# A change to a kernel

A Trainium2 kernel in Tile for eight cores. Each change is traced through the code before it is run; then its result is given, and at the end why.

## The inputs

From the reference program:

~~~python
kernel_name = 'mk_macaron_d1_jaxref_r4_f051a0'
~~~

The reference program's inputs, by name, type and shape, before any split over the cores:

~~~text
L0_attn_x: bfloat16 [1, 2048, 512]
L0_attn_wq: bfloat16 [512, 512]
L0_attn_wk: bfloat16 [512, 128]
L0_attn_wv: bfloat16 [512, 128]
L0_attn_wo: bfloat16 [512, 512]
L0_ffn_router_w: bfloat16 [8, 512]
L0_ffn_w1: bfloat16 [8, 512, 256]
L0_ffn_w2: bfloat16 [8, 512, 256]
L0_ffn_w3: bfloat16 [8, 256, 512]
~~~

## The kernel

This version passes the check below.

~~~python
import math
import ml_dtypes
import numpy as np
from concourse import bass, mybir
F = mybir.dt.float32
B = mybir.dt.bfloat16
AF = mybir.ActivationFunctionType
AL = mybir.AluOpType
ENG = mybir.EngineType
T, D, QH, KVH, HD, G = 2048, 512, 16, 4, 32, 4
NE, DFF = 8, 256
NC_ = 8
TOK = T // NC_
P = 128
GROUPS = [list(range(8))]
EPS = 1e-5
def input_shard_spec():
    return {}
def _tables():
    freqs = 1.0 / 10000.0 ** (np.arange(0, HD, 2, dtype=np.float32) / HD)
    t = np.arange(T, dtype=np.float32)
    ang = t[:, None] * freqs[None, :]
    cos = np.tile(np.cos(ang), (1, 2))
    sin = np.tile(np.sin(ang), (1, 2))
    cs = np.zeros((NC_, P, 2 * TOK + 16), np.float32)
    for c in range(NC_):
        tok = 8 * np.arange(TOK) + c
        cs[c, :, :TOK] = np.tile(cos[tok].T, (4, 1))
        cs[c, :, TOK:2 * TOK] = np.tile(sin[tok].T, (4, 1))
        p = np.arange(P)
        tk = 8 * (p % 16) + p // 16
        tq = 8 * np.arange(16) + c
        cs[c, :, 2 * TOK:] = (tk[:, None] <= tq[None, :])
    rot = np.zeros((P, 2 * P), np.float32)
    rot[:, :P] = np.eye(P)
    for g in range(4):
        for d in range(16):
            rot[g * 32 + d + 16, P + g * 32 + d] = -1.0
            rot[g * 32 + d, P + g * 32 + d + 16] = 1.0
    bf = ml_dtypes.bfloat16
    return cs.astype(bf), rot.astype(bf)
def kernel(tc, ins, outs):
    nc = tc.nc
    out = outs[0]
    x = ins["L0_attn_x"]
    cs_np, rot_np = _tables()
    cs_d = nc.inline_tensor(cs_np, name="rope_mask_tables")
    rot_d = nc.inline_tensor(rot_np, name="rot_ident")
    pid = nc.sync.partition_id()
    from contextlib import ExitStack
    with ExitStack() as es:
        cst = es.enter_context(tc.sbuf_pool(name="cst", bufs=1))
        wk_ = es.enter_context(tc.sbuf_pool(name="wrk", bufs=2))
        ps = es.enter_context(tc.psum_pool(name="ps", bufs=1))
        xr = x[0].rearrange("(j r) d -> r j d", r=NC_)
        xin = [cst.tile([P, D], B, name=f"xin{t}") for t in range(2)]
        w1 = [cst.tile([P, 4, DFF], B, name=f"w1_{e}") for e in range(NE)]
        w2 = [cst.tile([P, 4, DFF], B, name=f"w2_{e}") for e in range(NE)]
        w3 = [cst.tile([P, 2, D], B, name=f"w3_{e}") for e in range(NE)]
        src = [(w1, "L0_ffn_w1"), (w2, "L0_ffn_w2"), (w3, "L0_ffn_w3")]
        def load_w(eng, i, e):
            tl, nm = src[i]
            eng.dma_start(out=tl[e][:], in_=ins[nm][e].rearrange("(k p) f -> p k f", p=P))
        ri = cst.tile([P, 2 * P], B, name="ri")
        rw = cst.tile([NE, D], B, name="rw")
        load_w(nc.scalar, 0, 0)
        nc.scalar.dma_start(out=ri[:], in_=rot_d[:, :])
        nc.scalar.dma_start(out=rw[:], in_=ins["L0_ffn_router_w"][:, :])
        for t in range(2):
            nc.sync.dma_start(out=xin[t][:], in_=xr[bass.ds(pid, 1), t * P:(t + 1) * P, :].rearrange("o p d -> (o p) d"))
        load_w(nc.sync, 1, 0)
        load_w(nc.sync, 2, 0)
        for e in range(1, NE):
            for i in range(3):
                load_w(nc.sync, i, e)
        wk = cst.tile([P, 4, P], B, name="wk")
        nc.sync.dma_start(out=wk[:], in_=ins["L0_attn_wk"].rearrange("(p k) f -> p k f", p=P))
        wv = cst.tile([P, 4, P], B, name="wv")
        nc.sync.dma_start(out=wv[:], in_=ins["L0_attn_wv"].rearrange("(p k) f -> p k f", p=P))
        cs = cst.tile([P, 2 * TOK + 16], B, name="cs")
        nc.sync.dma_start(out=cs[:], in_=cs_d[bass.ds(pid, 1), :, :].rearrange("o p d -> (o p) d"))
        wq = cst.tile([P, 4, D], B, name="wq")
        nc.sync.dma_start(out=wq[:], in_=ins["L0_attn_wq"].rearrange("(p k) f -> p k f", p=P))
        wo = cst.tile([P, 4, D], B, name="wo")
        nc.sync.dma_start(out=wo[:], in_=ins["L0_attn_wo"].rearrange("(k p) f -> p k f", p=P))
        es.enter_context(tc.manual_schedule(engines={ENG.PE, ENG.Activation, ENG.DVE, ENG.Pool}))
        ident = ri[:, 0:P]
        rotm = ri[:, P:2 * P]
        mtile = lambda name, shape=(P, 512), dt=F: ps.tile(list(shape), dt, name=name, tag="m", bufs=2)
        nhalf = cst.tile([P, 1], F, name="nhalf")
        nc.gpsimd.memset(nhalf[:], -0.5)
        t8 = []
        for t in range(2):
            q_ = cst.tile([P, 8], F, name=f"t8_{t}")
            nc.vector.memset(q_[:], 3.0e38)
            t8.append(q_)
        KT = [cst.tile([P, 8, NC_, 16], B, name=f"KT{t}") for t in range(2)]
        VA = [cst.tile([P, 8, KVH * (HD + 1)], B, name=f"VA{t}") for t in range(2)]
        ev = [cst.tile([P, NC_, D], B, name=f"ev{t}") for t in range(2)]
        cc = es.enter_context(tc.collective(
            replica_groups=GROUPS, shared_outs=[a[:] for a in KT + VA + ev], sems=4))
        scopy, vcopy = nc.scalar.copy, nc.vector.tensor_copy
        def ln_stats(src):
            st = wk_.tile([P, 6], F, name="st", tag="st")
            mv = wk_.tile([P, 2], F, name="mv", tag="mv")
            ve = wk_.tile([P, 1], F, name="ve", tag="ve")
            rs = wk_.tile([P, 1], F, name="rs", tag="rs")
            nc.vector.bn_stats(st[:], src)
            nc.vector.bn_aggr(mv[:], st[:])
            nc.vector.tensor_scalar_add(ve[:], mv[:, 1:2], EPS)
            nc.gpsimd.tensor_tensor(rs[:], ve[:], nhalf[:], op=AL.pow)
            return src, mv, rs
        def ln_norm(st):
            src, mv, rs = st
            xn = wk_.tile([P, D], B, name="xn", tag="xn")
            nc.vector.tensor_scalar(xn[:], src, mv[:, 0:1], rs[:], op0=AL.subtract, op1=AL.mult)
            return xn
        def transpose_to(dst, xn, eng, strided=False):
            tp = mtile("tp", (P, 4, P), B)
            for k in range(4):
                nc.tensor.transpose(tp[:, k, :], xn[:, k::4] if strided else xn[:, k * P:(k + 1) * P], ident)
            eng(dst, tp[:])
        def router_logits(t, xnT):
            lg = mtile("lg", (P, NE))
            for k in range(4):
                nc.tensor.matmul(lg[:], xnT[:, k, :], rwT[:, k, :], start=(k == 0), stop=(k == 3))
            l = wk_.tile([P, NE], F, name="l", tag="l")
            nc.vector.tensor_copy(l[:], lg[:])
            return l
        def router_weights(t, l):
            m8 = wk_.tile([P, 8], F, name="m8", tag="m8")
            nc.vector.max(m8[:], l[:])
            mid = wk_.tile([P, 1], F, name="mid", tag="mid")
            nc.vector.tensor_scalar(mid[:], m8[:, 0:1], m8[:, 1:2], -0.5, op0=AL.add, op1=AL.mult)
            th = wk_.tile([P, NE], F, name="th", tag="th")
            nc.scalar.activation(th[:], l[:], AF.Tanh, bias=mid[:], scale=1.0)
            nc.vector.tensor_copy(t8[t][:, 0:2], m8[:, 0:2])
            r = wk_.tile([P, NE], F, name="r", tag="r")
            nc.vector.match_replace(r[:], t8[t][:], l[:], -3.0e38)
            sel = wk_.tile([P, NE], F, name="sel", tag="sel")
            nc.vector.tensor_tensor(sel[:], r[:], l[:], op=AL.not_equal)
            c0 = wk_.tile([P, NE], F, name="c0", tag="c0")
            nc.vector.scalar_tensor_tensor(c0[:], th[:], 1.0, sel[:], op0=AL.add, op1=AL.mult)
            c = wk_.tile([P, NE], B, name="c", tag="c")
            nc.vector.tensor_scalar(c[:], c0[:], 0.25, None, op0=AL.mult)
            return c
        def router_bcast(c, cb, eng):
            for h in range(2):
                cp = mtile("cp", (P, 4, P))
                for e in range(4):
                    nc.tensor.matmul(cp[:, e, :], c[:, 4 * h + e:4 * h + e + 1].to_broadcast([P, P]), ident, start=True, stop=True)
                eng(cb[:, 4 * h:4 * h + 4, :], cp[:])
        done = {}
        class Expert:
            def __init__(self, e, xnT, cb, n, tag):
                self.e, self.xnT, self.cb, self.n = e, xnT, cb, n
                self.gv = ps.tile([P, 2, 2, n], F, name="gv", tag=tag, bufs=2)
            def mms(self, i, w):
                for f in range(2):
                    for k in range(4):
                        nc.tensor.matmul(self.gv[:, i, f, :], w[:, k, f * P:(f + 1) * P], self.xnT[:, k, :], start=(k == 0), stop=(k == 3))
            def project(self):
                n = self.n
                self.mms(0, w1[self.e])
                self.mms(1, w2[self.e])
                th = wk_.tile([P, 2, n], F, name="fth", tag=f"fth{n}")
                nc.scalar.activation(th[:], self.gv[:, 0], AF.Tanh, scale=0.5)
                self.u = wk_.tile([P, 2, n], B, name="fu", tag=f"fu{n}")
                nc.vector.scalar_tensor_tensor(self.u[:], th[:], 1.0, self.gv[:, 0], op0=AL.add, op1=AL.mult)
                return self
            def combine(self):
                n = self.n
                uc = wk_.tile([P, 2, n], B, name="fuc", tag=f"fuc{n}")
                nc.vector.tensor_mul(uc[:], self.u[:], self.cb.unsqueeze(1).to_broadcast([P, 2, n]))
                self.h = wk_.tile([P, 2, n], B, name="fh", tag=f"fh{n}", bufs=10 if n == P else 5)
                nc.vector.scalar_tensor_tensor(self.h[:], uc[:], 0.5, self.gv[:, 1], op0=AL.mult, op1=AL.mult)
                return self
            def all(self):
                return self.project().combine()
            def down(self, acc, o=0):
                e, i = self.e, done.setdefault(id(acc), [0, acc])
                for f in range(2):
                    nc.tensor.matmul(acc[:], self.h[:, f, o:o + P], w3[e][:, f, :], start=(i[0] == 0 and f == 0), stop=(i[0] == NE - 1 and f == 1))
                i[0] += 1
        def ptile(name, tag, bufs=2):
            return ps.tile([P, D], F, name=name, tag=tag, bufs=bufs)
        xnTj = cst.tile([P, 4, 2, P], B, name="xnTj")
        cbj = cst.tile([P, NE, 2, P], B, name="cbj")
        st = [ln_stats(xin[t][:]) for t in range(2)]
        xn = [ln_norm(s_) for s_ in st]
        rwT = cst.tile([P, 4, NE], B, name="rwT")
        rps = mtile("rps", (P, 4, NE), B)
        for k in range(4):
            nc.tensor.transpose(rps[:, k, :], rw[:, k * P:(k + 1) * P], ri[0:NE, 0:NE])
        nc.scalar.copy(rwT[:], rps[:])
        for t in range(2):
            transpose_to(xnTj[:, :, t, :], xn[t], scopy)
        pd = []
        for kb in range(8):
            t_ = cst.tile([P, 4, 4, P], B, name=f"pd{kb}")
            if kb:
                nc.gpsimd.memset(t_[:, :, :, 0:16 * kb], 0.0)
            pd.append(t_)
        vb = [cst.tile([P, KVH, HD + 1], B, name=f"vb{t}") for t in range(2)]
        for t in range(2):
            nc.gpsimd.memset(vb[t][:], 1.0)
        acc1 = [ptile(f"acc1{t}", "o") for t in range(2)]
        x1 = [cst.tile([P, D], F, name=f"x1_{t}") for t in range(2)]
        xnT2 = [cst.tile([P, 4, P], B, name=f"xnT2_{t}") for t in range(2)]
        NJ = 4
        xj = xnTj[:].rearrange("p k t n -> p k (t n)")
        ls = [router_logits(t, xnTj[:, :, t, :]) for t in range(2)]
        cw = [router_weights(t, ls[t]) for t in range(2)]
        joint = [Expert(e, xj, cbj[:, e].rearrange("p t n -> p (t n)"), 2 * P, "s").project() for e in range(2)]
        for t in range(2):
            router_bcast(cw[t], cbj[:, :, t, :], scopy)
        for ex in joint:
            ex.combine()
        for e in range(2, NJ):
            joint.append(Expert(e, xj, cbj[:, e].rearrange("p t n -> p (t n)"), 2 * P, "s").all())
            joint[e - 2].down(acc1[0])
        def solo(e, t):
            return Expert(e, xnTj[:, :, t, :], cbj[:, e, t, :], P, "s")
        def ln2_stats(t):
            nc.vector.tensor_add(x1[t][:], acc1[t][:], xin[t][:])
            return ln_norm(ln_stats(x1[t][:]))
        pend = [joint[-2], joint[-1]]
        for i, e in enumerate(range(NJ, NE)):
            pend.append(solo(e, 0).all())
            pend.pop(0).down(acc1[0])
            if i < 2:
                joint[i].down(acc1[1], P)
        b = [solo(NJ, 1).all()]
        pend.pop(0).down(acc1[0])
        pend.pop(0).down(acc1[0])
        wkr = cst.tile([P, 4, KVH, 2, HD // 2], B, name="wkr")
        wkv = wk[:].rearrange("p k (g i d) -> p k g i d", g=4, i=2)
        for k in range(4):
            nc.gpsimd.tensor_scalar_mul(wkr[:, k, :, 0, :], wkv[:, k, :, 1, :], -1.0)
            nc.gpsimd.tensor_copy(wkr[:, k, :, 1, :], wkv[:, k, :, 0, :])
        xnA = ln2_stats(0)
        wqp = cst.tile([P, 4, 4, KVH, HD], B, name="wqp")
        for k in range(4):
            nc.vector.tensor_copy(wqp[:, k, :, :, :], wq[:, k, :].rearrange("p (g h d) -> p h g d", g=4, h=4))
        kT = [cst.tile([P, P], B, name=f"kT{t}") for t in range(2)]
        qT = [cst.tile([P, 4, P], B, name=f"qT{t}") for t in range(2)]
        def cos_sin(t):
            return cs[:, t * P:(t + 1) * P], cs[:, TOK + t * P:TOK + (t + 1) * P]
        def kv(t):
            X = xnT2[t]
            cosb, sinb = cos_sin(t)
            pk = ps.tile([P, 3, P], F, name="pk", tag="m", bufs=2)
            for i in range(3):
                for k in range(4):
                    if i == 2:
                        nc.tensor.matmul(pk[:, 2, :], X[:, k, :], wv[:, k, :], start=(k == 0), stop=(k == 3))
                    else:
                        w = wk[:, k, :] if i == 0 else wkr[:, k].rearrange("p g i d -> p (g i d)")
                        nc.tensor.matmul(pk[:, i, :], w, X[:, k, :], start=(k == 0), stop=(k == 3))
            ka = wk_.tile([P, P], F, name="ka", tag="ka")
            kb_ = wk_.tile([P, P], F, name="kb", tag="kb")
            nc.scalar.copy(vb[t][:, :, 0:HD], pk[:, 2, :].rearrange("p (g d) -> p g d", g=4))
            nc.vector.tensor_mul(ka[:], pk[:, 0, :], cosb)
            nc.vector.tensor_mul(kb_[:], pk[:, 1, :], sinb)
            nc.vector.tensor_add(kT[t][:], ka[:], kb_[:])
            n = cc.remote_dma_broadcast_einops(KT[t][:], kT[t][:], remote_sem=cc.sems[t], repeat="R p (k j) -> S p k R j", sizes={"k": 8})
            n += cc.remote_dma_broadcast_einops(VA[t][:], vb[t][:].rearrange("p g d -> p (g d)"), remote_sem=cc.sems[t], repeat="R (k j) f -> S (R j) k f", sizes={"k": 8})
            cc.wait_inc(cc.sems[t], n, acquire=[KT[t][:], VA[t][:]])
        def q_proj(t, eng):
            X = xnT2[t]
            pq = ps.tile([P, 4, P], F, name="pq", tag="m", bufs=2)
            for h in range(4):
                for k in range(4):
                    nc.tensor.matmul(pq[:, h, :], wqp[:, k, h].rearrange("p g d -> p (g d)"), X[:, k, :], start=(k == 0), stop=(k == 3))
            qb = wk_.tile([P, 4, P], B, name="qb", tag="qb")
            eng(qb[:], pq[:])
            return qb
        def q_rope(t, qb):
            cosb, sinb = cos_sin(t)
            pr = ps.tile([P, 4, P], F, name="pr", tag="m", bufs=2)
            nc.tensor.matmul(pr[:], rotm, qb[:], start=True, stop=True)
            a = wk_.tile([P, 4, P], B, name="ra", tag="ra")
            b_ = wk_.tile([P, 4, P], B, name="rb", tag="rb")
            nc.vector.tensor_mul(a[:], qb[:], cosb.unsqueeze(1).to_broadcast([P, 4, P]))
            nc.vector.tensor_mul(b_[:], pr[:], sinb.unsqueeze(1).to_broadcast([P, 4, P]))
            nc.vector.tensor_add(qT[t][:], a[:], b_[:])
        b.append(solo(NJ + 1, 1).all())
        joint[2].down(acc1[1], P)
        b.append(solo(NJ + 2, 1).all())
        b[0].down(acc1[1])
        transpose_to(xnT2[0][:], xnA, scopy, strided=True)
        joint[3].down(acc1[1], P)
        b[1].down(acc1[1])
        kv(0)
        b.append(solo(NJ + 3, 1).all())
        qb = q_proj(0, scopy)
        b[2].down(acc1[1])
        q_rope(0, qb)
        b[3].down(acc1[1])
        xnB = ln2_stats(1)
        scale = 1.0 / math.sqrt(HD)
        mask = cs[:, 2 * TOK:2 * TOK + 16]
        osb = [cst.tile([P, D], B, name=f"osb{t}") for t in range(2)]
        x2 = [cst.tile([P, D], F, name=f"x2_{t}") for t in range(2)]
        xnT3 = [cst.tile([P, 4, P], B, name=f"xnT3_{t}") for t in range(2)]
        cb2 = [cst.tile([P, NE, P], B, name=f"cb2_{t}") for t in range(2)]
        def attention(t, extra):
            o = [ps.tile([P, 8, HD + 1], F, name=f"o{i}", tag="o", bufs=2) for i in range(2)]
            nkb = 8 * (t + 1)
            def scores(kb):
                lo = max(0, 16 * (kb - 8 * t))
                diag = kb >= 8 * t
                kt = KT[kb // 8]
                pt = pd[kb - 8 * t] if diag else wk_.tile([P, 4, 4, P], B, name="pt", tag="pt", bufs=4)
                for gp in range(2):
                    s = ps.tile([P, 2, 4, P], F, name="sc", tag="s", bufs=2)
                    for gi in range(2):
                        g = 2 * gp + gi
                        nc.tensor.matmul(
                            s[:, gi, :, lo:P],
                            kt[32 * g:32 * g + 32, kb % 8, :, :].rearrange("p r j -> p (r j)"),
                            qT[t][32 * g:32 * g + 32, :, lo:P],
                            start=True, stop=True, tile_position=(32 * g, 0))
                    nc.scalar.activation(pt[:, 2 * gp:2 * gp + 2, :, lo:P], s[:, :, :, lo:P], AF.Exp, scale=scale)
                if diag:
                    dg = pt[:, :, :, lo:lo + 16].rearrange("p g h j -> p (g h) j")
                    nc.gpsimd.tensor_mul(dg, dg, mask.unsqueeze(1).to_broadcast([P, 16, 16]))
                return pt
            def pv(kb, pt):
                for g in range(4):
                    for h in range(4):
                        hh = 4 * g + h
                        nc.tensor.matmul(o[hh // 8][:, hh % 8, :], pt[:, g, h, :], VA[kb // 8][:, kb % 8, g * (HD + 1):(g + 1) * (HD + 1)],
                                         start=(kb == 0 and hh % 8 == 0), stop=(kb == nkb - 1), skip_group_check=True)
            pts = []
            for kb in range(nkb):
                pts.append(scores(kb))
                extra(kb)
                if kb >= 2:
                    pv(kb - 2, pts[kb - 2])
            pv(nkb - 2, pts[nkb - 2])
            pv(nkb - 1, pts[nkb - 1])
            for i in range(2):
                rd = wk_.tile([P, 8, 1], F, name="rd", tag="rd")
                nc.vector.reciprocal(rd[:], o[i][:, :, HD:HD + 1])
                nc.vector.tensor_mul(osb[t][:, 256 * i:256 * i + 256].rearrange("p (h d) -> p h d", h=8), o[i][:, :, 0:HD], rd[:].to_broadcast([P, 8, HD]))
        def out_proj(t, eng):
            oT = wk_.tile([P, 4, P], B, name="oT", tag="oT")
            transpose_to(oT[:], osb[t], eng)
            return oT
        def out_proj2(t, oT):
            po = mtile("po")
            for k in range(4):
                nc.tensor.matmul(po[:], oT[:, k, :], wo[:, k, :], start=(k == 0), stop=(k == 3))
            nc.vector.tensor_add(x2[t][:], po[:], x1[t][:])
            return ln_norm(ln_stats(x2[t][:]))
        box = {}
        def extra_a(kb):
            if kb == 2:
                transpose_to(xnT2[1][:], xnB, vcopy, strided=True)
            elif kb == 3:
                kv(1)
            elif kb == 4:
                box["qb"] = q_proj(1, vcopy)
            elif kb == 5:
                q_rope(1, box["qb"])
        attention(0, extra_a)
        ha = []
        def extra_b(kb):
            if kb == 1:
                box["oT"] = out_proj(0, vcopy)
            elif kb == 2:
                box["xn"] = out_proj2(0, box["oT"])
            elif kb == 4:
                transpose_to(xnT3[0][:], box["xn"], vcopy)
            elif kb == 5:
                box["c"] = router_weights(0, router_logits(0, xnT3[0][:]))
                ha.append(Expert(0, xnT3[0][:], cb2[0][:, 0, :], P, "m").project())
            elif kb == 6:
                router_bcast(box["c"], cb2[0][:], vcopy)
                ha[0].combine()
            if 6 <= kb < 13:
                ha.append(Expert(kb - 5, xnT3[0][:], cb2[0][:, kb - 5, :], P, "m").all())
        attention(1, extra_b)
        yb = [cst.tile([P, D], B, name=f"yb{t}") for t in range(2)]
        ov = out[0].rearrange("(t p r) d -> t p r d", t=2, r=NC_)
        def finish(t, acc):
            nc.vector.tensor_add(yb[t][:], acc[:], x2[t][:])
            n = cc.remote_dma_broadcast_einops(ev[t][:], yb[t][:], remote_sem=cc.sems[2 + t], repeat="R p f -> S p R f")
            cc.wait_inc(cc.sems[2 + t], n, acquire=[ev[t][:]])
            nc.sync.dma_start(out=ov[t], in_=ev[t][:])
        accA = ptile("acc2a", "s")
        for e in range(3):
            ha[e].down(accA)
        oT = out_proj(1, scopy)
        for e in range(3, 4):
            ha[e].down(accA)
        xnB = out_proj2(1, oT)
        for e in range(4, NE):
            ha[e].down(accA)
        transpose_to(xnT3[1][:], xnB, scopy)
        finish(0, accA)
        cB = router_weights(1, router_logits(1, xnT3[1][:]))
        hb = []
        for e in range(2):
            hb.append(Expert(e, xnT3[1][:], cb2[1][:, e, :], P, "o").project())
        router_bcast(cB, cb2[1][:], scopy)
        for e in range(2):
            hb[e].combine()
        accB = ptile("acc2b", "m")
        for e in range(2, NE):
            hb.append(Expert(e, xnT3[1][:], cb2[1][:, e, :], P, "o").all())
            hb[e - 2].down(accB)
        hb[-2].down(accB)
        hb[-1].down(accB)
        finish(1, accB)
~~~

## The check

Each version is built for the chip and then run in the instruction-level simulator with its race detector on. The run must end, and the outputs must be finite and agree with the reference within bounds. A version can fail by a data race, a semaphore race, a deadlock, NaN or inf, wrong values, a read of memory that it has not written, or a refusal by the build. The simulator fills memory that was never written with NaN and refuses most reads of bytes that still belong to an earlier tile. Tile gives a tile its slot at its first write; tiles of one tag take their slots in the order in which the code first writes them, while other ready work may be reordered; a deadlock over slots is found when the kernel is built. The race detector takes semaphore waits and drains, with what follows from them, as order. Queue order serves between TensorE's matmuls and transposes, except in the row-tile case below; on another engine it does not order a compute instruction's write after an earlier compute instruction's read, whatever the distance. It also counts as data races, when nothing orders them, two engines on one PSUM bank and 32-partition quadrant, reads included; two matmuls from different row tiles of one tiling mode into one bank and quadrant; and two Pool instructions in which different Q7 cores both read or both write the same 16 partitions, the cores being counted from each operand's start partition. A wait on an engine's compute instruction covers its earlier compute instructions. Most reads of SBUF or PSUM bytes last written under another tensor's name are refused, padding included.

## Change 1, to the kernel above

~~~diff
--- before.py
+++ after.py
@@ -52,6 +52,8 @@
         cst = es.enter_context(tc.sbuf_pool(name="cst", bufs=1))
         wk_ = es.enter_context(tc.sbuf_pool(name="wrk", bufs=2))
         ps = es.enter_context(tc.psum_pool(name="ps", bufs=1))
+        es1 = ExitStack()
+        ps1 = es1.enter_context(tc.psum_pool(name="ps1", bufs=1))
         xr = x[0].rearrange("(j r) d -> r j d", r=NC_)
         xin = [cst.tile([P, D], B, name=f"xin{t}") for t in range(2)]
         w1 = [cst.tile([P, 4, DFF], B, name=f"w1_{e}") for e in range(NE)]
@@ -94,6 +96,11 @@
             q_ = cst.tile([P, 8], F, name=f"t8_{t}")
             nc.vector.memset(q_[:], 3.0e38)
             t8.append(q_)
+        warm = cst.tile([P, D], B, name="warm")
+        nc.vector.memset(warm[:], 0.0)
+        wps = mtile("wps")
+        for i in range(11):
+            nc.tensor.matmul(wps[:], warm[:, 0:P], warm[:], start=True, stop=True)
         KT = [cst.tile([P, 8, NC_, 16], B, name=f"KT{t}") for t in range(2)]
         VA = [cst.tile([P, 8, KVH * (HD + 1)], B, name=f"VA{t}") for t in range(2)]
         ev = [cst.tile([P, NC_, D], B, name=f"ev{t}") for t in range(2)]
@@ -152,27 +159,31 @@
                 eng(cb[:, 4 * h:4 * h + 4, :], cp[:])
         done = {}
         class Expert:
-            def __init__(self, e, xnT, cb, n, tag):
-                self.e, self.xnT, self.cb, self.n = e, xnT, cb, n
-                self.gv = ps.tile([P, 2, 2, n], F, name="gv", tag=tag, bufs=2)
+            def __init__(self, e, xnT, cb, pool, tag, bufs):
+                n = self.n = P
+                self.e, self.xnT, self.cb = e, xnT, cb
+                self.gv = pool.tile([P, 2, 2, n], F, name="gv", tag=tag, bufs=bufs)
             def mms(self, i, w):
                 for f in range(2):
                     for k in range(4):
                         nc.tensor.matmul(self.gv[:, i, f, :], w[:, k, f * P:(f + 1) * P], self.xnT[:, k, :], start=(k == 0), stop=(k == 3))
+            def mm(self, i):
+                self.mms(i, (w1, w2)[i][self.e])
+                return self
             def project(self):
+                return self.mm(0).mm(1).silu()
+            def silu(self):
                 n = self.n
-                self.mms(0, w1[self.e])
-                self.mms(1, w2[self.e])
-                th = wk_.tile([P, 2, n], F, name="fth", tag=f"fth{n}")
+                th = wk_.tile([P, 2, n], F, name="fth", tag=f"fth{n}", bufs=3)
                 nc.scalar.activation(th[:], self.gv[:, 0], AF.Tanh, scale=0.5)
-                self.u = wk_.tile([P, 2, n], B, name="fu", tag=f"fu{n}")
+                self.u = wk_.tile([P, 2, n], B, name="fu", tag=f"fu{n}", bufs=4)
                 nc.vector.scalar_tensor_tensor(self.u[:], th[:], 1.0, self.gv[:, 0], op0=AL.add, op1=AL.mult)
                 return self
             def combine(self):
                 n = self.n
-                uc = wk_.tile([P, 2, n], B, name="fuc", tag=f"fuc{n}")
+                uc = wk_.tile([P, 2, n], B, name="fuc", tag=f"fuc{n}", bufs=3)
                 nc.vector.tensor_mul(uc[:], self.u[:], self.cb.unsqueeze(1).to_broadcast([P, 2, n]))
-                self.h = wk_.tile([P, 2, n], B, name="fh", tag=f"fh{n}", bufs=10 if n == P else 5)
+                self.h = wk_.tile([P, 2, n], B, name="fh", tag=f"fh{n}", bufs=12)
                 nc.vector.scalar_tensor_tensor(self.h[:], uc[:], 0.5, self.gv[:, 1], op0=AL.mult, op1=AL.mult)
                 return self
             def all(self):
@@ -207,32 +218,30 @@
         acc1 = [ptile(f"acc1{t}", "o") for t in range(2)]
         x1 = [cst.tile([P, D], F, name=f"x1_{t}") for t in range(2)]
         xnT2 = [cst.tile([P, 4, P], B, name=f"xnT2_{t}") for t in range(2)]
-        NJ = 4
-        xj = xnTj[:].rearrange("p k t n -> p k (t n)")
-        ls = [router_logits(t, xnTj[:, :, t, :]) for t in range(2)]
-        cw = [router_weights(t, ls[t]) for t in range(2)]
-        joint = [Expert(e, xj, cbj[:, e].rearrange("p t n -> p (t n)"), 2 * P, "s").project() for e in range(2)]
-        for t in range(2):
-            router_bcast(cw[t], cbj[:, :, t, :], scopy)
-        for ex in joint:
+        def ffn1(e, t):
+            return Expert(e, xnTj[:, :, t, :], cbj[:, e, t, :], ps1, "gv", 4)
+        cw = [router_weights(t, router_logits(t, xnTj[:, :, t, :])) for t in range(2)]
+        first = [ffn1(0, 0).project(), ffn1(0, 1).project()]
+        router_bcast(cw[0], cbj[:, :, 0, :], scopy)
+        first.append(ffn1(1, 0).mm(0))
+        router_bcast(cw[1], cbj[:, :, 1, :], scopy)
+        first[2].mm(1).silu()
+        for ex in first:
             ex.combine()
-        for e in range(2, NJ):
-            joint.append(Expert(e, xj, cbj[:, e].rearrange("p t n -> p (t n)"), 2 * P, "s").all())
-            joint[e - 2].down(acc1[0])
-        def solo(e, t):
-            return Expert(e, xnTj[:, :, t, :], cbj[:, e, t, :], P, "s")
+        queue = [(first[0], 0), (first[1], 1), (first[2], 0)]
+        for e, t in [(2, 0), (1, 1), (3, 0), (4, 0), (5, 0), (2, 1), (6, 0), (7, 0), (3, 1), (4, 1)]:
+            queue.append((ffn1(e, t).all(), t))
+            ex, u = queue.pop(0)
+            ex.down(acc1[u])
+            if len(queue) > 2 and (e, t) != (4, 1):
+                ex, u = queue.pop(0)
+                ex.down(acc1[u])
+        while queue[0][1] == 0:
+            ex, u = queue.pop(0)
+            ex.down(acc1[u])
         def ln2_stats(t):
             nc.vector.tensor_add(x1[t][:], acc1[t][:], xin[t][:])
             return ln_norm(ln_stats(x1[t][:]))
-        pend = [joint[-2], joint[-1]]
-        for i, e in enumerate(range(NJ, NE)):
-            pend.append(solo(e, 0).all())
-            pend.pop(0).down(acc1[0])
-            if i < 2:
-                joint[i].down(acc1[1], P)
-        b = [solo(NJ, 1).all()]
-        pend.pop(0).down(acc1[0])
-        pend.pop(0).down(acc1[0])
         wkr = cst.tile([P, 4, KVH, 2, HD // 2], B, name="wkr")
         wkv = wk[:].rearrange("p k (g i d) -> p k g i d", g=4, i=2)
         for k in range(4):
@@ -284,62 +293,70 @@
             nc.vector.tensor_mul(a[:], qb[:], cosb.unsqueeze(1).to_broadcast([P, 4, P]))
             nc.vector.tensor_mul(b_[:], pr[:], sinb.unsqueeze(1).to_broadcast([P, 4, P]))
             nc.vector.tensor_add(qT[t][:], a[:], b_[:])
-        b.append(solo(NJ + 1, 1).all())
-        joint[2].down(acc1[1], P)
-        b.append(solo(NJ + 2, 1).all())
-        b[0].down(acc1[1])
+        def ffn1_b(e):
+            queue.append((ffn1(e, 1).all(), 1))
+            queue.pop(0)[0].down(acc1[1])
+        ffn1_b(5)
         transpose_to(xnT2[0][:], xnA, scopy, strided=True)
-        joint[3].down(acc1[1], P)
-        b[1].down(acc1[1])
+        ffn1_b(6)
         kv(0)
-        b.append(solo(NJ + 3, 1).all())
         qb = q_proj(0, scopy)
-        b[2].down(acc1[1])
+        ffn1_b(7)
         q_rope(0, qb)
-        b[3].down(acc1[1])
+        for ex, u in queue:
+            ex.down(acc1[1])
         xnB = ln2_stats(1)
+        es1.close()
+        es2 = ExitStack()
+        ps2 = es2.enter_context(tc.psum_pool(name="ps2", bufs=1))
         scale = 1.0 / math.sqrt(HD)
         mask = cs[:, 2 * TOK:2 * TOK + 16]
         osb = [cst.tile([P, D], B, name=f"osb{t}") for t in range(2)]
         x2 = [cst.tile([P, D], F, name=f"x2_{t}") for t in range(2)]
         xnT3 = [cst.tile([P, 4, P], B, name=f"xnT3_{t}") for t in range(2)]
         cb2 = [cst.tile([P, NE, P], B, name=f"cb2_{t}") for t in range(2)]
-        def attention(t, extra):
+        def attention(t, order, extra):
             o = [ps.tile([P, 8, HD + 1], F, name=f"o{i}", tag="o", bufs=2) for i in range(2)]
-            nkb = 8 * (t + 1)
-            def scores(kb):
+            def scores(kb, pt, gp):
                 lo = max(0, 16 * (kb - 8 * t))
+                kt = KT[kb // 8]
+                s = ps2.tile([P, 2, 4, P], F, name="sc", tag="s", bufs=2)
+                for gi in range(2):
+                    g = 2 * gp + gi
+                    nc.tensor.matmul(
+                        s[:, gi, :, lo:P],
+                        kt[32 * g:32 * g + 32, kb % 8, :, :].rearrange("p r j -> p (r j)"),
+                        qT[t][32 * g:32 * g + 32, :, lo:P],
+                        start=True, stop=True, tile_position=(32 * g, 0))
+                nc.scalar.activation(pt[:, 2 * gp:2 * gp + 2, :, lo:P], s[:, :, :, lo:P], AF.Exp, scale=scale)
+                if kb >= 8 * t:
+                    dg = pt[:, 2 * gp:2 * gp + 2, :, lo:lo + 16].rearrange("p g h j -> p (g h) j")
+                    nc.vector.tensor_mul(dg, dg, mask.unsqueeze(1).to_broadcast([P, 8, 16]))
+            def pv(kb, pt, gp):
+                for h in range(8):
+                    g = 2 * gp + h // 4
+                    nc.tensor.matmul(o[gp][:, h, :], pt[:, g, h % 4, :], VA[kb // 8][:, kb % 8, g * (HD + 1):(g + 1) * (HD + 1)],
+                                     start=(kb == order[0] and h == 0), stop=(kb == order[-1]), skip_group_check=True)
+            prev = None
+            for i, kb in enumerate(order):
                 diag = kb >= 8 * t
-                kt = KT[kb // 8]
-                pt = pd[kb - 8 * t] if diag else wk_.tile([P, 4, 4, P], B, name="pt", tag="pt", bufs=4)
-                for gp in range(2):
-                    s = ps.tile([P, 2, 4, P], F, name="sc", tag="s", bufs=2)
-                    for gi in range(2):
-                        g = 2 * gp + gi
-                        nc.tensor.matmul(
-                            s[:, gi, :, lo:P],
-                            kt[32 * g:32 * g + 32, kb % 8, :, :].rearrange("p r j -> p (r j)"),
-                            qT[t][32 * g:32 * g + 32, :, lo:P],
-                            start=True, stop=True, tile_position=(32 * g, 0))
-                    nc.scalar.activation(pt[:, 2 * gp:2 * gp + 2, :, lo:P], s[:, :, :, lo:P], AF.Exp, scale=scale)
+                pt = pd[kb - 8 * t] if diag else wk_.tile([P, 4, 4, P], B, name="pt", tag="pt", bufs=3)
+                scores(kb, pt, 0)
                 if diag:
-                    dg = pt[:, :, :, lo:lo + 16].rearrange("p g h j -> p (g h) j")
-                    nc.gpsimd.tensor_mul(dg, dg, mask.unsqueeze(1).to_broadcast([P, 16, 16]))
-                return pt
-            def pv(kb, pt):
-                for g in range(4):
-                    for h in range(4):
-                        hh = 4 * g + h
-                        nc.tensor.matmul(o[hh // 8][:, hh % 8, :], pt[:, g, h, :], VA[kb // 8][:, kb % 8, g * (HD + 1):(g + 1) * (HD + 1)],
-                                         start=(kb == 0 and hh % 8 == 0), stop=(kb == nkb - 1), skip_group_check=True)
-            pts = []
-            for kb in range(nkb):
-                pts.append(scores(kb))
-                extra(kb)
-                if kb >= 2:
-                    pv(kb - 2, pts[kb - 2])
-            pv(nkb - 2, pts[nkb - 2])
-            pv(nkb - 1, pts[nkb - 1])
+                    scores(kb, pt, 1)
+                if prev:
+                    pv(*prev, 0)
+                if not diag:
+                    extra(i, 0)
+                    scores(kb, pt, 1)
+                if prev:
+                    pv(*prev, 1)
+                if diag:
+                    extra(i, 0)
+                extra(i, 1)
+                prev = (kb, pt)
+            for gp in range(2):
+                pv(*prev, gp)
             for i in range(2):
                 rd = wk_.tile([P, 8, 1], F, name="rd", tag="rd")
                 nc.vector.reciprocal(rd[:], o[i][:, :, HD:HD + 1])
@@ -355,33 +372,43 @@
             nc.vector.tensor_add(x2[t][:], po[:], x1[t][:])
             return ln_norm(ln_stats(x2[t][:]))
         box = {}
-        def extra_a(kb):
-            if kb == 2:
+        def extra_a(i, part):
+            if part == 0:
+                return
+            if i == 1:
                 transpose_to(xnT2[1][:], xnB, vcopy, strided=True)
-            elif kb == 3:
+            elif i == 2:
                 kv(1)
-            elif kb == 4:
+            elif i == 3:
                 box["qb"] = q_proj(1, vcopy)
-            elif kb == 5:
+            elif i == 4:
                 q_rope(1, box["qb"])
-        attention(0, extra_a)
+        attention(0, list(range(8)), extra_a)
         ha = []
-        def extra_b(kb):
-            if kb == 1:
+        def ffn2_a(e):
+            return Expert(e, xnT3[0][:], cb2[0][:, e, :], ps, "m", 2)
+        def extra_b(i, part):
+            if i >= 9:
+                if part == 0:
+                    ha.append(ffn2_a(i - 9).mm(0))
+                else:
+                    ha[-1].mm(1).silu().combine()
+                return
+            if part == 0:
+                return
+            if i == 1:
                 box["oT"] = out_proj(0, vcopy)
-            elif kb == 2:
+            elif i == 2:
                 box["xn"] = out_proj2(0, box["oT"])
-            elif kb == 4:
+            elif i == 5:
                 transpose_to(xnT3[0][:], box["xn"], vcopy)
-            elif kb == 5:
+            elif i == 6:
                 box["c"] = router_weights(0, router_logits(0, xnT3[0][:]))
-                ha.append(Expert(0, xnT3[0][:], cb2[0][:, 0, :], P, "m").project())
-            elif kb == 6:
+            elif i == 8:
                 router_bcast(box["c"], cb2[0][:], vcopy)
-                ha[0].combine()
-            if 6 <= kb < 13:
-                ha.append(Expert(kb - 5, xnT3[0][:], cb2[0][:, kb - 5, :], P, "m").all())
-        attention(1, extra_b)
+        attention(1, [0] + list(range(8, 16)) + list(range(1, 8)), extra_b)
+        es2.close()
+        ps3 = es.enter_context(tc.psum_pool(name="ps3", bufs=1))
         yb = [cst.tile([P, D], B, name=f"yb{t}") for t in range(2)]
         ov = out[0].rearrange("(t p r) d -> t p r d", t=2, r=NC_)
         def finish(t, acc):
@@ -389,28 +416,28 @@
             n = cc.remote_dma_broadcast_einops(ev[t][:], yb[t][:], remote_sem=cc.sems[2 + t], repeat="R p f -> S p R f")
             cc.wait_inc(cc.sems[2 + t], n, acquire=[ev[t][:]])
             nc.sync.dma_start(out=ov[t], in_=ev[t][:])
-        accA = ptile("acc2a", "s")
-        for e in range(3):
-            ha[e].down(accA)
+        accA = ps3.tile([P, D], F, name="accA", tag="acc", bufs=2)
+        ha.append(ffn2_a(7).all())
+        ha[0].down(accA)
         oT = out_proj(1, scopy)
-        for e in range(3, 4):
+        for e in range(1, 3):
             ha[e].down(accA)
         xnB = out_proj2(1, oT)
-        for e in range(4, NE):
+        for e in range(3, NE):
             ha[e].down(accA)
         transpose_to(xnT3[1][:], xnB, scopy)
         finish(0, accA)
+        def ffn2_b(e):
+            return Expert(e, xnT3[1][:], cb2[1][:, e, :], ps3 if e % 2 else ps, "gv" if e % 2 else "o", 2)
         cB = router_weights(1, router_logits(1, xnT3[1][:]))
-        hb = []
-        for e in range(2):
-            hb.append(Expert(e, xnT3[1][:], cb2[1][:, e, :], P, "o").project())
+        hb = [ffn2_b(e).project() for e in range(3)]
         router_bcast(cB, cb2[1][:], scopy)
-        for e in range(2):
-            hb[e].combine()
-        accB = ptile("acc2b", "m")
-        for e in range(2, NE):
-            hb.append(Expert(e, xnT3[1][:], cb2[1][:, e, :], P, "o").all())
-            hb[e - 2].down(accB)
-        hb[-2].down(accB)
-        hb[-1].down(accB)
+        for ex in hb:
+            ex.combine()
+        accB = ps3.tile([P, D], F, name="accB", tag="acc", bufs=2)
+        for e in range(3, NE):
+            hb.append(ffn2_b(e).all())
+            hb[e - 3].down(accB)
+        for ex in hb[-3:]:
+            ex.down(accB)
         finish(1, accB)
~~~

### Trace

1. The diff by hunk.
- Pools: `ps1` (PSUM) opens in its own `ExitStack`. It is closed after `xnB = ln2_stats(1)`. `ps2` is opened then and closed after attention(1), and `ps3` opens last.
- Warm-up: an SBUF tile `warm`, and 11 matmuls into `wps` (tag "m").
- `Expert`: always n = 128, with pool, tag and bufs as arguments. `mm` and `silu` are split out. Buffers: fth 3, fu 4, fuc 3, fh 12.
- FFN1: the joint 256-token experts are replaced by per-half experts with a `queue`.
- Attention: `order` list, `scores` and `pv` per head pair, mask moved from Pool to DVE, `pt` bufs 4 to 3, and s from `ps2`.
- `extra_a` and `extra_b`: re-indexed by position and part.
- Tail: `accA` and `accB` on `ps3` "acc", and second experts alternating between `ps` "o" and `ps3` "gv".

2. PSUM banks. `ps` holds "m" 2 × 1 bank and "o" 2 × 1 bank, which is 4. A `gv` of [P,2,2,128] fp32 is 2048 B, one bank, so `ps1` with bufs 4 takes 4, total 8. `ps2`: "s" is [P,2,4,128] fp32 = 4096 B, 2 banks × 2 = 4, total 8. `ps3`: "acc" 2 + "gv" 2 = 4, total 8. The Trainium skill gives 8 banks per partition, so all three phases fit exactly, provided that `ps1` and `ps2` are closed before their successor opens. `es1.close()` precedes `es2 = ExitStack()`, and `es2.close()` precedes `ps3`. `es1` closes while later contexts of `es` (manual schedule, collective) are still open, but no later PSUM pool is open at that point.

3. SBUF. New: warm 1024 B. fth was 4096 + 2048 and is now 3 × 1024 = 3072. fu was 2048 + 1024 and is now 2048. fuc was 3072 and is now 1536. fh was 5120 + 5120 and is now 12 × 512 = 6144. pt falls by 4096. The net is a decrease.

4. Warm-up. Does anything read unwritten bytes? `nc.vector.memset(warm[:], 0.0)` covers all 512 columns before `nc.tensor.matmul(wps[:], warm[:, 0:P], warm[:], ...)`. Output is 512 fp32 columns, one bank, and `wps` has no reader. The next "m" tiles are `rps` (K = 8 rows) and `tp`. If `rps` shared the `wps` bank, the pair would be a 128-row matmul and a small row tile at row 0. These are not two row tiles of one tiling mode, and with two slots `rps` can take the other. Later `tp` is full-array, so queue order serves.

5. FFN1 queue by hand. Start: [00, 01, 10] (expert, half).
- (2,0): append, down 00, length 3 > 2 so down 01, leaving [10, 20].
- (1,1): down 10, length 2, leaving [20, 11].
- (3,0): down 20. (4,0): down 11. (5,0): down 30. (2,1): down 40, leaving [50, 21].
- (6,0): down 50. (7,0): down 21. (3,1): down 60. (4,1): down 70, leaving [31, 41].
- The `while queue[0][1] == 0` body does not run.

`acc1[0]` has received 0 to 7, eight downs, so `i[0] == NE - 1` puts stop on the last, before `ln2_stats(0)`. `acc1[1]` has 0, 1, 2. `ffn1_b(5)` downs 31, (6) downs 41, (7) downs 51, and the final `for` downs 61 and 71: eight. Weight index `w3[e]` is the expert's own.

6. Can gv slots deadlock under the manual order? Three `first` experts hold three of four slots, and `ffn1(2,0)` takes the fourth. `ffn1(1,1)` needs the slot of 00, whose last reader is `ex.combine()`, already issued. From there each `.all()` ends with its combine. `u`: three live of 4. `h`: at most four in FFN1, and eight `ha` tiles against 12 later.

7. Split `mm`: does the start flag of a later group damage an earlier one? All four (i,f) groups lie in one bank. Each start clears only bits, not data, by the skill's PSUM page, and every group is complete before the next starts. In `extra_b`, the matmuls between `mm(0)` and `mm(1)` go to "s" and "o" banks. `silu` reads only after `mm(1)`. The Tanh and the DVE reads of this bank are ordered by the `th` dependency, and bank tracking covers the rest.

8. Router reorder: `cw` now runs logits and weights per half. The `l`, `m8`, `mid`, `th` and `c` tiles have two buffers and two halves. `combine` for half 1 follows `router_bcast(cw[1], ...)`, so `cbj` is written first. The four `cp` tiles rotate through two "m" slots, drained by ACT copies in the same order.

9. Attention indexing. `pv`: g = 2gp + h//4, so head 4g + h%4 = 8gp + h, matching `o[gp][:, h, :]` and the old `o[hh // 8][:, hh % 8]`. `start=(kb == order[0] and h == 0)` clears each o bank once, and heads 1 to 7 find clear bits and overwrite. The stop is at `order[-1]`: 7 in both calls. Attention(1) order [0, 8..15, 1..7] has 16 distinct blocks.

10. Diagonal tiles. lo = 16(kb − 8t): attention(1) at kb 8 gives 0, at kb 12 gives 64, at kb 15 gives 112. Exp writes lo:128, and columns below lo keep the Pool memset of `pd`. The second use of `pd` overwrites only that range again, after the `pv` reads of attention(0), an ordinary tracked dependency. Could `pv(…, 1)` precede its mask? For a diagonal block both `scores` calls, masks included, are issued before the next trip's `pv`.

11. The mask on DVE: `dg` is [P,8,16] from a [2,4,16] slice whose strides 512 and 128 merge. Input and output APs are identical and both inputs start at partition 0, so neither the overlap warning for partial overlaps nor the quadrant rule applies. It is one writer after ACT and before PE, across engines, with tracked waits.

12. Score tiles: g = 0,1 (or 2,3) write gi = 0 and 1, each 2048 B, separate banks. A slot's reuse by other row tiles waits for the Exp that read the earlier ones. The first use of former `gv` banks follows DVE `combine` reads, and `accA` follows Exp reads. `pt`: two are live at once of 3.

13. Extras. Attention(0): transpose at 1, `kv(1)` at 2, q at 3, rope at 4; KT[1] and qT[1] are produced before attention(1), whose first use of block 8 is at i = 1. Its wait is already issued with `acquire`, so the earlier use only stalls. In attention(1): oT 1, po 2, xnT3 5, router 6, bcast 8, then i = 9..15 give experts 0 to 6, all on non-diagonal trips, so part 0 precedes part 1. `ffn2_a(7).all()` makes eight. One `gv` of "m" is live at a time.

14. Tail. `accA`: ha[0], 1..2, 3..7 = eight downs. `hb`: experts 0 and 2 use "o", 1 uses "gv", all within two slots, combined after `router_bcast`. "o" follows the DVE reads of attention(1). e = 3..7 down 0..4, then `hb[-3:]` downs 5, 6, 7: eight. `accA` and `accB` have own slots.

15. Pool loses the mask products. The remaining `pow`, memset and `wkr` instructions all start at partition 0, so no two cores meet on one partition group.

16. Weighing: no fault was found. The riskiest new access is the reuse of `ps1` banks by the row-tiled `sc` writes after `es1.close()`. It is closed by each expert's `combine`, the last `gv` reader, issued before `xnB = ln2_stats(1)`, with the pool release tracked. The forecast is a pass, with residual risk in the out-of-nesting pool closing and the unread `wps`.

Verdict before the run: it passes the check (chance of passing: 83 in 100).

### Result

The version passed the check.

## Why change 1 passed

A near version deadlocked:

~~~text
concourse.bass_interp.DeadlockException: Deadlock detected!
Tile fu_400 (needed by I-401, InstTensorScalarPtr from kernel.py::180) is waiting for a slot of tag 'fu128' of pool 'wrk' (bufs=2); all of that tag's slots are held by fu_334, fu_355.
If the tiles on a line above must be live at the same time, raise bufs= for their tag or give some of them another tag.
Core 0, ins I-403, InstTensorTensor from kernel.py::185 deadlocked waiting for instruction I-401, InstTensorScalarPtr from kernel.py::180 to start in instruction I-403
[cut]
~~~

From that version to this one:

~~~diff
--- before.py
+++ after.py
@@ -175,12 +175,12 @@
             def silu(self):
                 n = self.n
-                th = wk_.tile([P, 2, n], F, name="fth", tag=f"fth{n}")
+                th = wk_.tile([P, 2, n], F, name="fth", tag=f"fth{n}", bufs=3)
                 nc.scalar.activation(th[:], self.gv[:, 0], AF.Tanh, scale=0.5)
-                self.u = wk_.tile([P, 2, n], B, name="fu", tag=f"fu{n}")
+                self.u = wk_.tile([P, 2, n], B, name="fu", tag=f"fu{n}", bufs=4)
                 nc.vector.scalar_tensor_tensor(self.u[:], th[:], 1.0, self.gv[:, 0], op0=AL.add, op1=AL.mult)
                 return self
             def combine(self):
                 n = self.n
-                uc = wk_.tile([P, 2, n], B, name="fuc", tag=f"fuc{n}")
+                uc = wk_.tile([P, 2, n], B, name="fuc", tag=f"fuc{n}", bufs=3)
                 nc.vector.tensor_mul(uc[:], self.u[:], self.cb.unsqueeze(1).to_broadcast([P, 2, n]))
                 self.h = wk_.tile([P, 2, n], B, name="fh", tag=f"fh{n}", bufs=12)
~~~

The place that breaks most easily is the start of the first FFN. `first = [ffn1(0, 0).project(), ffn1(0, 1).project()]` writes two `u` tiles, and `first[2].mm(1).silu()` writes a third, before `for ex in first: ex.combine()` reads any. Each `u` keeps its slot until its own `tensor_mul` in `combine`, so three slots of `fu128` are needed at once. `bufs=4` in `silu` supplies them.

The near version left that tag at the pool's two. Its message says `fu_400` waits while `fu_334` and `fu_355` hold all slots: the third `u` against the first two. I-403, a TensorTensor from line 185, which by the header of the diff below is the `tensor_mul` of `combine`, is behind I-401 in the fixed DVE order, yet it must run to free a slot. That closes a cycle.

The deciding rule comes from the message and the stated check: a tile takes its slot at its first write, and all of the tag's slots were still held.

The same diff raises `fth` and `fuc` to 3. The message names neither: each `th` is read by its own `silu` and each `uc` by its own `combine`, so two slots likely suffice (not run). The tail, `hb = [ffn2_b(e).project() for e in range(3)]`, needs the same three.

On a chip. No chip run of this version is shown, and a pass in the simulator leaves that open.

The trace in hindsight. Step 6 decided it: "`u`: three live of 4" is the count that the near version's two slots cannot hold. It gave this a clause, and step 16 ranked the reuse of the `ps1` banks as riskier; the near run points to `fu` instead. Step 14 did not repeat the count for the tail, where it is again three. Step 13 is false at "Its wait is already issued with `acquire`": `cc.wait_inc` by default executes nothing; it declares the count, and later reads of KT[1] and VA[1] wait for it. Recounted and right: the queue order, eight downs into each of the four accumulators, eight banks in each phase, and the byte sums of step 3. The pass settles in the simulator the doubts on the out-of-nesting pool closing and the unread `wps`.

To carry over. When a change puts more producers ahead of their consumers under a fixed engine order, count the tiles of each tag written before the first release, and compare with that tag's `bufs`, scratch tags such as `fu128` as well as PSUM tags.
